# A change to a kernel

A Trainium2 kernel in raw Bass. Each change is traced through the code before it is run; then its result is given, and at the end why.

## The inputs

From the reference program:

~~~python
kernel_name = 'mk_flamingo_gated_d2_seqx_r4_8d3de0'
~~~

The reference program's inputs, by name, type and shape:

~~~text
x: float32 [16, 256, 256]
ctx_1024: float32 [16, 256, 256]
g_xattn: float32 [2]
g_ffn: float32 [2]
L0_xattn_Wq: float32 [256, 256]
L0_xattn_Wk: float32 [256, 256]
L0_xattn_Wv: float32 [256, 256]
L0_ffn_gate_w: float32 [32, 256]
L0_ffn_e_bias: float32 [32]
L0_ffn_up_w: float32 [32, 128, 256]
L0_ffn_down_w: float32 [32, 256, 128]
L0_ffn_shared_up_w: float32 [512, 256]
L0_ffn_shared_down_w: float32 [256, 512]
L1_xattn_wq: float32 [256, 256]
L1_xattn_bq: float32 [256]
L1_xattn_wk: float32 [256, 256]
L1_xattn_bk: float32 [256]
L1_xattn_wv: float32 [256, 256]
L1_xattn_bv: float32 [256]
L1_xattn_wo: float32 [256, 256]
L1_xattn_bo: float32 [256]
L1_ffn_W_fc: float32 [1024, 256]
L1_ffn_W_proj: float32 [256, 1024]
~~~

## The kernel

This version passes the check below. Parts that the changes do not touch are left out, as marked.

~~~python
from contextlib import ExitStack
import numpy as np
import concourse.bass as bass
from concourse import mybir
F32 = mybir.dt.float32
F16 = mybir.dt.float16
I32 = mybir.dt.int32
ALU = mybir.AluOpType
ACT = mybir.ActivationFunctionType
AX_X = mybir.AxisListType.X
P = 128
NB, SEQ, D = 16, 256, 256
DT = D // P
PAIR = 2
T = PAIR * SEQ
TT = T // P
GROUPS = NB // PAIR
EXPERTS, SHARED = 32, 4
CHUNKS = EXPERTS + SHARED
FC = 8
TOP_GROUPS, TOP_K = 4, 6
EXPERT_GROUPS = 8
ROUTED_SCALE = 2.5
HEADS, HD = 16, 16
STEPS, BETA, THRESHOLD = 5, 0.9, 1.0
EPS = 1e-5
SX = 16.0
SW = 256.0
SR = 8.0
SM = 16.0
SF = 1.0 / 16.0
# ... lines 32 to 37 stand in the diff
    at = 0
    for name, n in sizes:
# ... lines 40 to 60 left out
class Signal:
    def __init__(self, sem, events):
        self.sem = sem
        self.events = list(events)
    def at(self, g, event):
        return HEAD + g * len(self.events) + self.events.index(event) + 1
def wait(eng, sem, value):
    if not isinstance(value, int) or value > 0:
        eng.wait_ge(sem, value)
class Banks:
    def __init__(self, banks, full, read, steps):
        self.banks, self.full, self.read, self.steps = banks, full, read, list(steps)
# ... lines 73 to 78 left out
    def read_at(self, g, step, done=1):
# ... lines 80 to 101 left out
class Events:
    def __init__(self, sem, each=1):
        self.sem, self.each = sem, each
    def at(self, n, k=0):
        return n * self.each + k + 1
# ... lines 107 to 113 left out
        for _ in range(STEPS):
# ... lines 115 to 129 left out
def constants():
# ... lines 131 to 137 left out
    scale = scale_vec[None, :] ** (pos / np.float32(512.0))[:, None]
# ... lines 139 to 153 left out
    put("expert", np.tile(np.arange(EXPERTS), (P, 1)))
# ... lines 155 to 157 left out
def build(nc, x, ctx, gates, weights0, weights_r, weights1, consts, ebias, bqk, bv, x_mid, ct_mid, xs, ys, den_mid, out):
    with ExitStack() as whole:
        sem = lambda name: whole.enter_context(nc.semaphore(name))
        psum = [whole.enter_context(nc.psum_tensor(f"bank{b}", [P, 512], F32)) for b in range(8)]
        def sb(name, shape, dt=F32, to=whole):
            return to.enter_context(nc.sbuf_tensor(name, shape, dt))
# ... lines 164 to 170 stand in the diff
        tanh_g = sb("tanh_g", [P, 4])
        step_of = sb("step_of", [P, 4])
# ... lines 173 to 179 left out
        layer0 = whole.enter_context(ExitStack())
        w0_hi, w0_lo = (sb(f"w0_{n}", [P, WCOLS[0]], F16, layer0) for n in ("hi", "lo"))
        w_hi, w_lo = (w0_hi, w1_hi), (w0_lo, w1_lo)
        w_routed = sb("w_routed", [P, (EXPERTS + 1) * 2 * RCOLS], F16, layer0)
        cnt = sb("cnt", [P, EXPERTS], to=layer0)
        over = sb("over", [P, EXPERTS, T * GROUPS // TILE], to=layer0)
        tiles = [sb(f"tiles{n}", [P, 16 + EXPERTS], to=layer0) for n in range(2)]
        begun = sb("begun", [P, EXPERTS], to=layer0)
# ... lines 188 to 197 stand in the diff
        def weight(part, name, start, n):
            layer, at, _ = WEIGHTS[name]
# ... lines 200 to 209 left out
        tab_bank = psum[7]
        counted, tabled, tab_full, tab_in = (sem(f"t_{n}") for n in ("counted", "tabled", "tab_full", "tab_in"))
        tallied = sem("tallied")
        with ExitStack() as first:
            stage = sb("stage", [P, STAGES, STAGE[0]], to=first)
            block = first.enter_context(nc.Block())
            n = STAGE[0]
            @block.sync
            def _(sp):
                for t, src in ((table[:, :], consts), (bias_qk[:, :], bqk),
                               (bias_e[:, :], ebias.partition_broadcast(P)),
                               (bias_v[:, :], bv.partition_broadcast(P)),
                               (gate_in[:, :], gates.partition_broadcast(P))):
                    sp.dma_start(t, src).then_inc(consts_in, 16)
                for s in range(STAGES):
                    sp.dma_start(stage[:, s, :], weights0[:, s * n:(s + 1) * n]).then_inc(loaded[s], 16)
            @block.scalar
            def _(act):
                act.wait_ge(consts_in, 5 * 16)
                nc.scalar.activation(tanh_g[:, :], gate_in[:, :], ACT.Tanh).then_inc(tanh_done, 1)
                for s in range(STAGES):
                    act.wait_ge(loaded[s], 16)
                    nc.scalar.activation(w0_hi[:, s * n:(s + 1) * n], stage[:, s, :], ACT.Copy, scale=SW) \
                      .then_inc(rounded, 1)
            @block.vector
            def _(dve):
                nc.vector.memset(minus_half[:, :], -0.5).then_inc(setup_done, 1)
                dve.wait_ge(consts_in, 5 * 16)
                nc.vector.memset(ones16[:, :], 1.0)
                nc.vector.memset(zeros[:, :], 0.0)
                nc.vector.tensor_copy(tri16[:, :], const("tri"))
                nc.vector.tensor_copy(ident16[:, :], ident).then_inc(setup_done, 1)
                dve.wait_ge(tanh_done, 1)
                for k, undo in enumerate((1.0, 1 / SW, 1 / SW, 1 / STEPS)):
                    nc.vector.tensor_scalar(step_of[:, k:k + 1], tanh_g[:, k:k + 1], undo, None, ALU.mult) \
                      .then_inc(setup_done, 1)
                for s in range(STAGES):
                    dve.wait_ge(rounded, s + 1)
                    cols = slice(s * n, (s + 1) * n)
                    nc.vector.scalar_tensor_tensor(out=w0_lo[:, cols], in0=stage[:, s, :], scalar=SW,
                                                   in1=w0_hi[:, cols], op0=ALU.mult, op1=ALU.subtract) \
                      .then_inc(split, 1)
# ... lines 252 to 277 left out
        with ExitStack() as first:
            x_tok = [w1_lo[:, n * 2 * TT * D:(n + 1) * 2 * TT * D].bitcast(F32).rearrange("p (t d) -> p t d", t=TT)
# ... lines 280 to 286 left out
            var_eps, rstd, shift = ([sb(f"{n}_{k}", [P, TT], to=first) for k in range(2)]
                                    for n in ("var_eps", "rstd", "shift"))
            xt_hi, xt_lo = (sb(f"xt_{n}", [P, DT, T], F16, first) for n in ("hi", "lo"))
# ... lines 290 to 297 stand in the diff
            biased = sb("biased", [P, TT, EXPERTS], to=first)
            pair_hi = sb("pair_hi", [P, TT * EXPERT_GROUPS, 2], to=first)
# ... lines 300 to 304 left out
            g_mask = sb("g_mask", [P, TT, EXPERT_GROUPS], to=first)
            e_pad = sb("e_pad", [P, TT, EXPERTS + 2], to=first)
# ... lines 307 to 319 stand in the diff
            K_AT, X_AT, V_AT, Q_AT, S_AT, O_AT = 6, 10, 13, 19, 38, 46
# ... lines 321 to 327 stand in the diff
            ringm = Banks(psum[4:6], sem("a_mid_full"), [sem(f"a_mid_read{b}") for b in range(2)],
                          ["s0", "s1", "o0", "o1", "f_hi", "f_lo", "logits"])
            ringu = Banks(psum[6:8], sem("a_up_full"), [sem(f"a_up_read{b}") for b in range(2)],
                          ["up0", "up1", "up2", "up3", "rank"])
            x_in = [sem(f"a_x_in{r}") for r in range(4)]
            x_out = [sem(f"a_x_out{r}") for r in range(4)]
            ctx_in, ct_out = sem("a_ctx_in"), sem("a_ct_out")
            var_done, rsqrt, shifted, normed = ([Signal(sem(f"a_{n}{k}"), [0]) for k in range(2)]
                                                for n in ("var", "rsqrt", "shifted", "normed"))
            ctx_high, ctx_low = Signal(sem("a_ctx_high"), [0]), Signal(sem("a_ctx_low"), [0])
            x_high = Signal(sem("a_x_high"), ["x0", "x1"])
            turned = Signal(sem("a_turned"), [0])
# ... lines 340 to 346 stand in the diff
            down_done = Signal(sem("a_down_done"), range(SHARED))
            x_done = Signal(sem("a_x_done"), [0, 1])
# ... lines 349 to 352 left out
            block = first.enter_context(nc.Block())
# ... lines 354 to 363 left out
            def _(sp):
                def load_x(g):
                    wait(sp, x_out[g % 4], 16 * (g // 4))
# ... lines 367 to 398 left out
            def steps_pe(pe, g):
# ... lines 400 to 488 left out
                def rank():
# ... lines 490 to 493 left out
                    tts = slice(g * TT, (g + 1) * TT)
# ... lines 495 to 512 left out
            def _(pe):
                pe.wait_ge(preset, 1)
                turns(pe, steps_pe)
                for s in (f"up{SHARED - 1}", "rank"):
                    ringu.wait_read(pe, GROUPS - 1, s)
                wait(pe, tallied, GROUPS)
# ... lines 519 to 525 stand in the diff
            def steps_act(act, g):
                def high_ctx():
                    act.wait_ge(ctx_in, 16 * (g + 1))
# ... lines 529 to 531 left out
                    nc.scalar.activation(ct_hi, ctx_t[:, :, :], ACT.Copy, scale=SX).then_inc(ctx_high.sem, 1)
# ... lines 533 to 545 left out
                def normalise(k):
# ... lines 547 to 551 left out
                    for tt in range(TT):
                        ins = nc.scalar.activation(xn[k][:, tt, :], x_tok[g % 4][:, tt, :], ACT.Identity,
# ... lines 554 to 593 left out
            def _(act):
                def high_routed(e):
                    act.wait_ge(routed_in, 16 * (EXPERTS // AT_ONCE))
                    wait(act, routed_split, e)
                    nc.scalar.activation(routed_half(e, 0), raw(e), ACT.Copy, scale=SW).then_inc(routed_high, 1)
                turns(act, steps_act, [(LAST_STEP * e, high_routed, e) for e in range(EXPERTS)])
# ... lines 600 to 612 left out
            def steps_dve(dve, g):
# ... lines 614 to 616 left out
                def done(ins):
                    dve.drain()
# ... lines 619 to 682 left out
                def route_groups():
                    for tt in range(TT):
                        ins = V.max(top8[:, tt, :], g_pad[:, tt, :])
                    done(ins)
                    for tt in range(TT):
                        ins = V.match_replace(g_out[:, tt, :], top8[:, tt, :], g_pad[:, tt, :], -BIG)
                    done(ins)
                    done(V.tensor_scalar(g_mask[:, :, :], g_out[:, :, 0:EXPERT_GROUPS], -BIG, None, ALU.is_equal))
                    for tt in range(TT):
                        ins = V.tensor_tensor(e_pad[:, tt, 0:EXPERTS].rearrange("p (g f) -> p g f", f=4),
# ... lines 693 to 695 left out
                def route_experts():
                    for tt in range(TT):
                        ins = V.max(top8[:, tt, :], e_pad[:, tt, :])
                    done(ins)
                    for tt in range(TT):
                        ins = V.match_replace(e_out[:, tt, :], top8[:, tt, :], e_pad[:, tt, :], -BIG)
                    done(ins)
                def count_chosen():
# ... lines 704 to 709 left out
                    V.tensor_tensor(before[:, g + 1, :], before[:, g, :], tally[:, :], ALU.add).then_inc(tallied, 1)
                def find_slots():
# ... lines 712 to 718 left out
                    for tt in range(TT):
                        ins = V.max(slot8[:, tt, :], slot[:, tt, :])
# ... lines 721 to 723 left out
                    V.tensor_scalar(slot_row[p][:, :, :], slot8[:, :, 0:TOP_K], -1.0, None, ALU.add) \
                     .then_inc(slotted.sem, 1)
                def weigh():
                    done(V.scalar_tensor_tensor(out=chosen[:, :, :], in0=e_out[:, :, 0:EXPERTS], scalar=-BIG,
                                                in1=score[:, :, :], op0=ALU.is_equal, op1=ALU.mult))
                    done(V.tensor_reduce(total[:, :], chosen[:, :, :], AX_X, ALU.add))
# ... lines 730 to 744 stand in the diff
                     .then_inc(hid_lo_done.sem, 1)
                def add_shared(n):
                    dve.wait_ge(down_done.sem, down_done.at(g, SHARED - 1))
                    rows = xs_tok[:, 2 * n:2 * n + 2, :].rearrange("p t d -> p (t d)")
                    V.scalar_tensor_tensor(out=rows, in0=acc[n][:, :], scalar=step_of[:, 1:2], in1=rows,
                                           op0=ALU.mult, op1=ALU.add).then_inc(x_done.sem, 1)
# ... lines 751 to 763 left out
            def _(dve):
# ... lines 765 to 772 left out
                def count_tiles():
# ... lines 774 to 777 left out
                    dve.drain()
                    V.tensor_tensor(over[:, :, :], cnt[:, :].unsqueeze(2).to_broadcast([P, EXPERTS, T * GROUPS // TILE]),
                                    const("full").unsqueeze(1).to_broadcast([P, EXPERTS, T * GROUPS // TILE]), ALU.is_gt)
                    dve.drain()
                    V.tensor_reduce(tiles[0][:, 16:], over[:, :, :], AX_X, ALU.add)
                    dve.drain()
                    for n, s in enumerate((1, 2, 4, 8, 16)):
                        V.tensor_tensor(tiles[(n + 1) % 2][:, 16:], tiles[n % 2][:, 16:],
                                        tiles[n % 2][:, 16 - s:16 + EXPERTS - s], ALU.add)
                        dve.drain()
                    return tiles[1][:, 16:]
                def lay_out(ends):
                    V.tensor_scalar(begun[:, :], ends, const("tile")[:, 0:1], None, ALU.is_le)
                    V.scalar_tensor_tensor(out=bases[:, :], in0=ends, scalar=float(TILE), in1=cnt[:, :],
                                           op0=ALU.mult, op1=ALU.subtract)
                    dve.drain()
                    V.tensor_reduce(whose[:, :], begun[:, :], AX_X, ALU.add)
# ... lines 795 to 800 stand in the diff
                                           in1=mine[:, :], op0=ALU.add, op1=ALU.mult)
# ... lines 802 to 808 stand in the diff
                p = g % 2
                def power(k):
# ... lines 811 to 814 left out
                def turn_k():
# ... lines 816 to 818 left out
                    nc.gpsimd.tensor_tensor(rot["k"][:, 1, :], rot["k"][:, 1, :], rot["k"][:, 3, :], ALU.add) \
                      .then_inc(turned.sem, 1)
                def send(tt, k):
                    if (tt, k) == (0, 0):
# ... lines 823 to 838 stand in the diff
                turns(pool, steps_pool)
        with ExitStack() as second:
# ... lines 841 to 847 stand in the diff
            hid_hi, hid_lo = (sb(f"hid_tile_{n}", [P, NH, 2 * TILE], F16, second) for n in ("hi", "lo"))
            y = sb("y_tile", [P, NO, 2, D], to=second)
            stage1 = [sb(f"stage1_{n}", [P, STAGE[1]], to=second) for n in range(2)]
            PAIRS = TILES // 2
            LAG = 2
# ... lines 853 to 858 stand in the diff
            down_full, y_done = sem("t_down_full"), [sem(f"t_y_done{j}") for j in range(2)]
            loaded1 = [sem(f"t_weights1_loaded{n}") for n in range(2)]
            rounded1, split1 = sem("t_weights1_rounded"), sem("t_weights1_split")
            block = second.enter_context(nc.Block())
            def entries(eng, row, batch, sets, most):
                at = batch * BATCH_TILES
                eng.reg_load(sets[batch % 2], tab_row[0:1, row, at:at + BATCH_TILES])
                return [eng.snap(r, min_val=0, max_val=most) for r in sets[batch % 2]]
            @block.sync
            def _(sp):
                sets = [[sp.alloc_register(f"row{n}_{i}") for i in range(BATCH_TILES)] for n in range(2)]
                n1 = STAGE[1]
                for i in range(2):
                    sp.dma_start(stage1[i % 2][:, :], weights1[:, i * n1:(i + 1) * n1]).then_inc(loaded1[i % 2], 16)
                for r in range(3):
                    sp.wait_ge(sent[r], SENT * len(range(r, GROUPS, 3)))
                sp.wait_ge(tab_in, 1)
                row_of = []
                def store(tile):
                    sp.wait_ge(y_done[tile % 2], tile // 2 + 1)
                    sp.dma_start(ys[tile * TILE:(tile + 1) * TILE, :].rearrange("(p h) d -> p h d", p=P),
                                 y[:, tile % NO, :, :]).then_inc(stored[tile % NO], 16)
                for n in range(PAIRS + 6):
                    if n < PAIRS:
# ... lines 883 to 888 stand in the diff
                              .then_inc(rows_loaded[n % NR], 16)
                    if n >= 6:
                        for j in range(2):
                            store(2 * (n - 6) + j)
                    if n % 8 == 0 and 2 <= n // 8 + 1 < PIECES1:
                        i = n // 8 + 1
                        sp.wait_ge(split1, i - 1)
                        sp.dma_start(stage1[i % 2][:, :], weights1[:, i * n1:(i + 1) * n1]).then_inc(loaded1[i % 2], 16)
                for b in range(NO):
                    sp.wait_ge(stored[b], 16 * TILES // NO)
            @block.tensor
            def _(pe):
                sets = [[pe.alloc_register(f"col{n}_{i}") for i in range(BATCH_TILES)] for n in range(2)]
                pe.wait_ge(tab_in, 1)
                col_of = []
                def turn_rows(n):
                    pe.wait_ge(rows_loaded[n % NR], 32 * (n // NR + 1))
                    for j in range(2):
                        wait(pe, rows_turned[j], n)
                        bank = turn_bank[j][:, :].bitcast(F16)
                        for c in range(2 * DT):
                            for h in range(2):
                                mm = pe.transpose(bank[:, c * TILE + h * P:c * TILE + (h + 1) * P],
                                                  rows[n % NR][:, j, h, c * P:(c + 1) * P], ident16[:, :])
                        mm.then_inc(rows_full[j], 1)
                def up(n):
                    for j in range(2):
                        pe.wait_ge(rows_turned[j], n + 1)
                    wait(pe, relu_done, n - 1)
                    for j in range(2):
                        parts = [(w_routed[:, bass.ds(col_of[2 * n + j] + dt * P, P)],
                                  w_routed[:, bass.ds(col_of[2 * n + j] + (RCOLS + dt * P), P)],
# ... lines 921 to 923 left out
                def down(n):
                    pe.wait_ge(hid_lo_done, n + 1)
                    for j in range(2):
                        tile = 2 * n + j
                        wait(pe, y_done[tile % 2], (tile - NY) // 2 + 1)
                        b_hi = w_routed[:, bass.ds(col_of[tile] + DT * P, D)]
                        b_lo = w_routed[:, bass.ds(col_of[tile] + (RCOLS + DT * P), D)]
                        for h in range(2):
                            rows = slice(j * TILE + h * P, j * TILE + (h + 1) * P)
# ... lines 933 to 947 left out
            def _(act):
                n1 = STAGE[1]
                def turned_rows(n):
                    act.wait_ge(rows_full[0], n + 1)
                    wait(act, up_full, n - NX + 1)
                    nc.scalar.activation(xt[n % NX][:, 0, :, :].rearrange("p c t -> p (c t)"),
                                         turn_bank[0][:, :].bitcast(F16), ACT.Copy).then_inc(rows_turned[0], 1)
                turned_rows(0)
                for n in range(PAIRS + LAG):
                    if n + 1 < PAIRS:
                        turned_rows(n + 1)
                    if n < PAIRS:
                        act.wait_ge(up_full, n + 1)
                        wait(act, hid_done, n - 1)
                        nc.scalar.activation(relu[:, n % 2, :], up_bank[n % 2][:, :], ACT.Relu, scale=1 / (SX * SW)) \
                          .then_inc(relu_done, 1)
                    if 1 <= n <= PAIRS:
                        m = n - 1
                        act.wait_ge(hid_done, m + 1)
                        wait(act, down_full, 2 * (m - NH + 1))
                        nc.scalar.activation(hid_hi[:, m % NH, :], hid[:, m % 2, :], ACT.Copy).then_inc(hid_hi_done, 1)
                    if n >= LAG:
# ... lines 970 to 977 stand in the diff
                        nc.scalar.activation(w1_hi[:, i * n1:(i + 1) * n1], stage1[i % 2][:, :], ACT.Copy, scale=SW) \
                          .then_inc(rounded1, 1)
            @block.vector
            def _(dve):
                n1 = STAGE[1]
                def y_rows(step):
                    if step == 0:
# ... lines 985 to 987 left out
                        dve.drain()
                        V.tensor_tensor(y_slot[:, :, :], y_slot[:, :, :], rank1[:, :, :], ALU.add)
                        dve.drain()
# ... lines 991 to 993 left out
                    else:
                        dve.drain()
                        V.tensor_scalar(y_row[:, :, :], y_top[:, :, 0:TOP_K], -1.0, None, ALU.add).then_inc(y_row_in, 1)
                def turned_rows(n):
                    dve.wait_ge(rows_full[1], n + 1)
                    wait(dve, up_full, n - NX + 1)
# ... lines 1000 to 1002 left out
                for n in range(PAIRS + LAG):
                    if n + 1 < PAIRS:
                        turned_rows(n + 1)
                    if n < PAIRS:
                        dve.wait_ge(relu_done, n + 1)
                        wait(dve, hid_hi_done, n - 1)
                        wait(dve, hid_lo_done, n - 1)
                        V.tensor_tensor(hid[:, n % 2, :], relu[:, n % 2, :], relu[:, n % 2, :], ALU.mult).then_inc(hid_done, 1)
                    if 1 <= n <= PAIRS:
                        m = n - 1
                        dve.wait_ge(hid_hi_done, m + 1)
                        V.tensor_tensor(hid_lo[:, m % NH, :], hid[:, m % 2, :], hid_hi[:, m % NH, :], ALU.subtract) \
                         .then_inc(hid_lo_done, 1)
                    if n >= LAG:
# ... lines 1017 to 1024 stand in the diff
                        i = n // 8
                        dve.wait_ge(rounded1, i + 1)
# ... lines 1027 to 1038 stand in the diff
            moments, moments_f = (sb(f"moments1{n}", [P, TT, 2], to=second) for n in ("", "_f"))
            var_eps, rstd, shift = (sb(f"{n}1", [P, TT], to=second) for n in ("var_eps", "rstd", "shift"))
            var_eps_f, rstd_f, shift_f = (sb(f"{n}1_f", [P, PAIR], to=second) for n in ("var_eps", "rstd", "shift"))
            xt_hi, xt_lo = (sb(f"xt1_{n}", [P, DT, T], F16, second) for n in ("hi", "lo"))
# ... lines 1043 to 1046 left out
            ROLES = 3 * HD
# ... lines 1048 to 1058 left out
            hid_hi, hid_lo = (sb(f"hid1_{n}", [P, 2, 2 * SEQ], F16, second) for n in ("hi", "lo"))
            spikes = sb("spikes", [P, 2 * D], to=second)
            LEAST_DRIVE = spike_thresholds()
            heads, pairs = range(HEADS), range(HEADS // 2)
# ... lines 1063 to 1069 stand in the diff
            MAX_AT = TURN
            TURN_AT = MAX_AT + ROW
# ... lines 1072 to 1089 left out
            tail = Ring(psum[7:8], sem("c_tail_full"), [sem("c_tail_read")],
                        by_slot([(ROW * n + at, (n, s)) for n in range(NQ)
                                 for s, at in [("wo", WO_AT), ("f", F_AT)]
# ... lines 1093 to 1100 stand in the diff
            qk_high, qk_low = (Events(sem(f"c_qk_{n}"), 4) for n in ("high", "low"))
            values = Events(sem("c_values"), TT)
            stacked = [sem(f"c_stacked{r}") for r in range(NST)]
            STACKED = 12 * 16
            max_high, max_done = Events(sem("c_max_high")), Events(sem("c_max_done"))
            max_stacked = sem("c_max_stacked")
            mixing, mix_read = Events(sem("c_mixing"), HEADS // BATCH), Events(sem("c_mix_read"), 2)
            den_in, den_saved, inverse_in = sem("c_den_in"), sem("c_den_saved"), sem("c_inverse_in")
            inverted, att_done, att_high, att_low = (Events(sem(f"c_{n}")) for n in ("inverted", "att", "att_high", "att_low"))
            x_mixed, f_high = Events(sem("c_x_mixed")), Events(sem("c_f_high"))
            hid_done, hid_high, hid_low, down_done = (Events(sem(f"c_{n}"), UPS)
                                                      for n in ("hid", "hid_high", "hid_low", "down"))
            counted, fired = Events(sem("c_counted")), Events(sem("c_fired"))
            preset = sem("c_preset")
            block = second.enter_context(nc.Block())
# ... lines 1116 to 1175 left out
            def _(sp):
                sp.dma_start(ct[0][:, :, :, :].rearrange("p n d t -> p (n d t)"), ct_mid[0]).then_inc(ctx_in[0], 16)
                sp.dma_start(x_tok[0][:, :, :], x_mid[0]).then_inc(x_in[0], 16)
                turns(sp, steps_sp)
                for r in range(NXT):
                    sp.wait_ge(x_out[r], 16 * PAIR * len(range(r, GROUPS, NXT)))
# ... lines 1182 to 1308 left out
            def _(pe):
                turns(pe, steps_pe)
            def steps_act(act, g):
# ... lines 1312 to 1341 left out
                def exponents(n, j):
                    for h in (2 * j, 2 * j + 1):
# ... lines 1344 to 1346 left out
                        nc.scalar.activation(prob[:, h % NPR, :, :], seconds.bank((n, h))[:, :], ACT.Exp,
                                             scale=float(HD) ** -0.5).then_inc(seconds.reader((n, h)), 1)
# ... lines 1349 to 1359 left out
                def normalise_f(n):
# ... lines 1361 to 1363 left out
                    for k in range(2):
                        ins = nc.scalar.activation(xn_f[:, k, :], x_of(n)[:, k, :], ACT.Identity,
                                                   bias=shift_f[:, k:k + 1], scale=rstd_f[:, k:k + 1])
                    ins.then_inc(normed_f.sem, 1)
                def high_f(n):
                    tail.wait_full(act, (n, "f"))
                    nc.scalar.activation(xf_hi[:, :, :].rearrange("p d q -> p (d q)"), tail.bank((n, "f"))[:, :], ACT.Copy,
                                         scale=SX).then_inc(f_high.sem, 1)
                def rectify(n, i):
                    tail.wait_full(act, (n, f"up{i}"))
                    wait(act, hid_low.sem, hid_low.at(n, i) - 2)
                    nc.scalar.activation(hid[:, i % 2, :], tail.bank((n, f"up{i}"))[:, :], ACT.Relu,
                                         scale=SF ** 0.5 / (SX * SW)).then_inc(tail.reader((n, f"up{i}")), 1)
# ... lines 1377 to 1383 left out
                steps = ([(FRONT[f"k{m}"] + 1, biased, "k", m, 0, 2) for m in range(2)]
# ... lines 1385 to 1395 left out
            def _(act):
                turns(act, steps_act)
            V = nc.vector
            def steps_dve(dve, g):
                p = g % 2
                def moments_of(src, count, to, var, done):
                    for k in range(count):
                        V.bn_stats(stats[:, k, :], src[:, k, :])
                    dve.drain()
                    for k in range(count):
# ... lines 1406 to 1423 stand in the diff
                def shift_x():
                    dve.wait_ge(rsqrt.sem, rsqrt.at(g))
                    V.scalar_tensor_tensor(out=shift[:, :], in0=moments[:, :, 0], scalar=-1.0, in1=rstd[:, :],
                                           op0=ALU.mult, op1=ALU.mult).then_inc(shifted.sem, 1)
# ... lines 1428 to 1436 left out
                def add_bias_v(n):
# ... lines 1438 to 1440 left out
                    for half in range(2):
                        ins = V.scalar_tensor_tensor(
# ... lines 1443 to 1489 left out
                def low_f(n):
                    dve.wait_ge(f_high.sem, f_high.at(n))
                    V.scalar_tensor_tensor(out=xf_lo[:, :, :].rearrange("p d q -> p (d q)"), in0=tail.bank((n, "f"))[:, :],
                                           scalar=SX, in1=xf_hi[:, :, :].rearrange("p d q -> p (d q)"),
                                           op0=ALU.mult, op1=ALU.subtract).then_inc(tail.reader((n, "f")), 1)
# ... lines 1495 to 1498 left out
                def count(n):
                    dve.wait_ge(down_done.sem, down_done.at(n, UPS - 1))
                    V.tensor_scalar(spikes[:, :], acc[:, :], LEAST_DRIVE[0] * (SW * SF), None, ALU.is_ge)
                    for least in LEAST_DRIVE[1:]:
                        dve.drain()
                        ins = V.scalar_tensor_tensor(out=spikes[:, :], in0=acc[:, :], scalar=least * (SW * SF),
                                                     in1=spikes[:, :], op0=ALU.is_ge, op1=ALU.add)
                    ins.then_inc(counted.sem, 1)
                def add_spikes(n):
                    dve.wait_ge(counted.sem, counted.at(n))
# ... lines 1509 to 1516 stand in the diff
                         + [(FRONT[f"v{n}"] + 1, add_bias_v, n) for n in range(2)])
                for n, late in sequences(g):
                    steps += ([(MAX_AT + 2 * j + 1 + late, row_maxima, n, j) for j in pairs]
# ... lines 1520 to 1527 left out
            def _(dve):
                for t in k_stack:
                    ins = V.memset(t[:, :, :], SM)
                ins.then_inc(preset, 1)
                for t in v_one:
# ... lines 1533 to 1545 stand in the diff
                def power_f(n):
                    pool.wait_ge(var_f.sem, var_f.at(n))
                    nc.gpsimd.tensor_tensor(rstd_f[:, :], var_eps_f[:, :], minus_half[:, 0:PAIR], ALU.pow) \
# ... lines 1549 to 1555 stand in the diff
            @block.gpsimd
            def _(pool):
                for s in stored:
                    pool.wait_ge(s, 16 * TILES // len(stored))
# ... lines 1560 to 1568 stand in the diff
    from concourse.bass_utils import run_bass_kernel_spmd as _run
    a = {k: np.asarray(v) for k, v in inputs.items()}
    def tokens(v):
        return np.ascontiguousarray(v.reshape(GROUPS, TT, P, D).transpose(0, 2, 1, 3))
    def rows(w, cols=None):
# ... lines 1574 to 1605 left out
    arrays = {f"in_{k}": np.ascontiguousarray(v) for k, v in arrays.items()}
    nc = _bacc.Bacc("TRN2", target_bir_lowering=False, num_devices=1)
# ... lines 1608 to 1614 stand in the diff
    build(nc, *aps, x_mid, ct_mid, xs, ys, den_mid, out)
    r = _run(nc, [arrays], core_ids=[0])
    got = r.results[0]["out_x"]
    return got.reshape(GROUPS, P, TT, D).transpose(0, 2, 1, 3).reshape(NB, SEQ, D)
~~~

## The check

Each version is built for the chip and then run in the instruction-level simulator with its race detector on. The run must end, and the outputs must be finite and agree with the reference within bounds. A version can fail by a data race, a semaphore race, a deadlock, NaN or inf, wrong values, a read of memory that it has not written, or a refusal by the build. The simulator fills memory that was never written with NaN and refuses most reads of bytes that still belong to an earlier tile.

## Change 1, to the kernel above

~~~diff
--- before.py
+++ after.py
@@ -32,6 +32,7 @@
 BIG = 1.0e30
 TILE = 256
 TILES = 128
+ROW_COLS = 2 * D + 2 * EXPERTS
 ROOM = NB * SEQ + TILE
 WEIGHTS = {}
 def pack(part, sizes):
@@ -164,7 +165,6 @@
         w1_hi, w1_lo = (sb(f"w1_{n}", [P, WCOLS[1]], F16) for n in ("hi", "lo"))
         table = sb("table", [P, CCOLS])
         tri16, ones16, ident16 = (sb(f"{n}16", [P, P], F16) for n in ("tri", "ones", "ident"))
-        share = sb("share", [P, GROUPS * TT, TOP_K])
         y_row = sb("y_row", [P, GROUPS * TT, TOP_K], I32)
         minus_half = sb("minus_half", [P, TT])
         gate_in = sb("gate_in", [P, 4])
@@ -188,10 +188,10 @@
         whose = sb("whose", [P, 1], to=layer0)
         start_row = sb("start_row", [P, EXPERTS], to=layer0)
         mine = sb("mine", [P, EXPERTS], to=layer0)
-        tab = sb("tab", [P, 2], to=layer0)
-        tab_row = sb("tab_row", [1, 2, TILES], I32, layer0)
+        tab = sb("tab", [P, 3], to=layer0)
+        tab_row = sb("tab_row", [1, 3, TILES], I32, layer0)
         bases = sb("bases", [P, EXPERTS], to=layer0)
-        zeros = sb("zeros", [P, TILE * 2 * D // P], F16, layer0)
+        zeros = sb("zeros", [P, TILE * ROW_COLS // P], F16, layer0)
         mask = sb("mask", [P, GROUPS * TT, EXPERTS], F16, layer0)
         before = sb("before", [P, GROUPS + 1, EXPERTS], F16, layer0)
         rank1 = sb("rank1", [P, GROUPS * TT, EXPERTS], to=layer0)
@@ -290,8 +290,11 @@
             rot = {s: sb(f"rot_{s}", [P, 4, T], to=first) for s in "qk"}
             val = sb("val", [P, TT, D], to=first)
             sc = sb("sc", [P, PAIR, SEQ + P], to=first)
-            x_row = [w1_hi[:, n * 2 * TT * D:(n + 1) * 2 * TT * D].rearrange("p (t n d) -> p t n d", t=TT, n=2)
-                     for n in range(3)]
+            x_rows = [w1_hi[:, n * TT * ROW_COLS:(n + 1) * TT * ROW_COLS] for n in range(2)] \
+                + [sb("x_rows2", [P, TT * ROW_COLS], F16, first)[:, :]]
+            x_whole = [r.rearrange("p (t c) -> p t c", t=TT) for r in x_rows]
+            x_row = [r[:, :, 0:2 * D].rearrange("p t (n d) -> p t n d", n=2) for r in x_whole]
+            x_share = [r.bitcast(F32).rearrange("p (t c) -> p t c", t=TT)[:, :, D:D + EXPERTS] for r in x_rows]
             xf_hi, xf_lo = (sb(f"xf_{n}", [P, DT, T], F16, first) for n in ("hi", "lo"))
             expo = sb("expo", [P, TT, EXPERTS], to=first)
             score = sb("score", [P, TT, EXPERTS], to=first)
@@ -307,13 +310,11 @@
             e_out = sb("e_out", [P, TT, EXPERTS + 2], to=first)
             chosen = sb("chosen", [P, TT, EXPERTS], to=first)
             total = sb("total", [P, TT], to=first)
-            combine = sb("combine", [P, TT, EXPERTS], to=first)
             tally = sb("tally", [P, EXPERTS], to=first)
             base_row = sb("base_row", [P, TT, EXPERTS], to=first)
             slot = sb("slot", [P, TT, EXPERTS], to=first)
             slot8 = sb("slot8", [P, TT, 8], to=first)
             slot_row = [sb(f"slot_row{p}", [P, TT, TOP_K], I32, first) for p in range(2)]
-            picked = sb("picked", [P, TT, TOP_K, EXPERTS], to=first)
             hid = sb("hid", [P, 2, T], to=first)
             hid_hi, hid_lo = (sb(f"hid_{n}", [P, 2, T], F16, first) for n in ("hi", "lo"))
             TURN = 36
@@ -321,7 +322,7 @@
             NORM_AT, ROW_AT, F_AT, ROUTE_AT = 52, 61, 64, (74, 77, 80, 83, 86)
             LAST_STEP = 3
             UP_AT, UP_STEP, DOWN_LAG = 72, 5, 8
-            RANK_AT, SLOT_AT, WEIGH_AT, SEND_AT, X_OUT_AT = 88, 91, 97, 93, 99
+            RANK_AT, SLOT_AT, WEIGH_AT, SEND_AT, X_OUT_AT = 88, 91, 87, 93, 99
             acc = psum[0:2]
             ringf = Banks(psum[2:4], sem("a_front_full"), [sem(f"a_front_read{b}") for b in range(2)],
                           ["k0", "k1", "x0", "x1", "v0", "v1", "q0", "q1"])
@@ -340,7 +341,7 @@
             row_high, row_low = Signal(sem("a_row_high"), [0]), Signal(sem("a_row_low"), [0])
             scored = Signal(sem("a_scored"), [0])
             masked = Signal(sem("a_masked"), [0])
-            slotted = Signal(sem("a_slotted"), [0])
+            slotted, weighed = (Signal(sem(f"a_{n}"), [0]) for n in ("slotted", "weighed"))
             hid_done = Signal(sem("a_hid_done"), range(SHARED))
             hid_hi_done = Signal(sem("a_hid_hi_done"), range(SHARED))
             hid_lo_done = Signal(sem("a_hid_lo_done"), range(SHARED))
@@ -519,7 +520,7 @@
                 pe.matmul(tab_bank[:, 0:EXPERTS], ones16[:, :], before[:, GROUPS, :], start=True, stop=True) \
                   .then_inc(counted, 1)
                 pe.wait_ge(tabled, 1)
-                for n in range(2):
+                for n in range(3):
                     mm = pe.matmul(tab_bank[0:32, P + n * P:P + (n + 1) * P], tab[:, n:n + 1].to_broadcast([P, 32]), ident,
                                    start=True, stop=True)
                 mm.then_inc(tab_full, 1)
@@ -730,15 +731,8 @@
                     done(V.tensor_scalar(total[:, :], total[:, :], 1e-20, None, ALU.add))
                     done(V.reciprocal(total[:, :], total[:, :]))
                     done(V.tensor_scalar(total[:, :], total[:, :], ROUTED_SCALE, step_of[:, 1:2], ALU.mult, ALU.mult))
-                    V.tensor_tensor(combine[:, :, :], chosen[:, :, :],
-                                    total[:, :].unsqueeze(2).to_broadcast([P, TT, EXPERTS]), ALU.mult)
-                    done(V.tensor_tensor(picked[:, :, :, :],
-                                         slot[:, :, :].unsqueeze(2).to_broadcast([P, TT, TOP_K, EXPERTS]),
-                                         slot8[:, :, 0:TOP_K].unsqueeze(3).to_broadcast([P, TT, TOP_K, EXPERTS]),
-                                         ALU.is_equal))
-                    done(V.tensor_tensor(picked[:, :, :, :], picked[:, :, :, :],
-                                         combine[:, :, :].unsqueeze(2).to_broadcast([P, TT, TOP_K, EXPERTS]), ALU.mult))
-                    done(V.tensor_reduce(share[:, tts, :], picked[:, :, :, :], AX_X, ALU.add))
+                    V.tensor_tensor(x_share[g % 3], chosen[:, :, :],
+                                    total[:, :].unsqueeze(2).to_broadcast([P, TT, EXPERTS]), ALU.mult).then_inc(weighed.sem, 1)
                 def low(f):
                     dve.wait_ge(hid_hi_done.sem, hid_hi_done.at(g, f))
                     V.tensor_tensor(hid_lo[:, f % 2, :], hid[:, f % 2, :], hid_hi[:, f % 2, :], ALU.subtract) \
@@ -795,6 +789,7 @@
                     V.tensor_tensor(start_row[:, :], const("room"), bases[:, :], ALU.subtract)
                     dve.drain()
                     V.tensor_scalar(mine[:, :], const("expert"), whose[:, 0:1], None, ALU.is_equal)
+                    V.tensor_scalar(tab[:, 2:3], whose[:, :], float(EXPERTS - 1), None, ALU.min)
                     V.tensor_scalar(tab[:, 1:2], whose[:, :], float(EXPERTS - 1), float(2 * RCOLS), ALU.min, ALU.mult)
                     dve.drain()
                     V.scalar_tensor_tensor(out=start_row[:, :], in0=start_row[:, :], scalar=const("tile")[:, 1:2],
@@ -802,7 +797,7 @@
                     dve.drain()
                     V.tensor_reduce(tab[:, 0:1], start_row[:, :], AX_X, ALU.add).then_inc(tabled, 1)
                     dve.wait_ge(tab_full, 1)
-                    V.tensor_copy(tab_row[:, :, :].rearrange("p n t -> p (n t)"), tab_bank[0:1, P:3 * P]).then_inc(tab_in, 1)
+                    V.tensor_copy(tab_row[:, :, :].rearrange("p n t -> p (n t)"), tab_bank[0:1, P:4 * P]).then_inc(tab_in, 1)
                 turns(dve, steps_dve, [(LAST_STEP * e + 1, low_routed, e) for e in range(EXPERTS)])
                 lay_out(count_tiles())
             def steps_pool(pool, g):
@@ -823,16 +818,17 @@
                         if g == 0:
                             pool.wait_ge(zeros_in, 16 * EXPERTS)
                         pool.wait_ge(row_low.sem, row_low.at(g, 0))
+                        pool.wait_ge(weighed.sem, weighed.at(g, 0))
                         pool.wait_ge(slotted.sem, slotted.at(g, 0))
                     nc.gpsimd.indirect_dma_start(xs[:, :], bass.IndirectOffsetOnAxis(slot_row[p][:, tt, k:k + 1], axis=0),
-                                                 x_row[g % 3][:, tt, :, :].rearrange("p n d -> p (n d)"), None) \
+                                                 x_whole[g % 3][:, tt, :], None) \
                       .then_inc(sent[g % 3], 16)
                 return ([(2, power, 0), (K_AT + 7, turn_k), (NORM_AT + 2, power, 1)]
                         + [(SEND_AT + 5 * (tt * TOP_K + k) // 4, send, tt, k) for tt in range(TT) for k in range(TOP_K)])
             @block.gpsimd
             def _(pool):
                 for s in (*var_done, *rsqrt, *shifted, *normed, ctx_high, ctx_low, x_high, turned, row_high, row_low, scored, masked,
-                          slotted, hid_done, hid_hi_done, hid_lo_done, down_done, x_done):
+                          slotted, weighed, hid_done, hid_hi_done, hid_lo_done, down_done, x_done):
                     pool.sem_inc(s.sem, HEAD)
                 for s in (*ringf.read, *ringm.read, *ringu.read):
                     pool.sem_inc(s, HEAD)
@@ -841,7 +837,9 @@
             y_slot = sb("y_slot", [P, GROUPS * TT, EXPERTS], to=second)
             y_top = sb("y_top", [P, GROUPS * TT, 8], to=second)
             NR, NX, NH, NY, NO = 3, 3, 3, 4, 8
-            rows = [sb(f"row_tile{b}", [P, 2, 2, 2 * D], F16, second) for b in range(NR)]
+            rows = [sb(f"row_tile{b}", [P, 2, 2, ROW_COLS], F16, second) for b in range(NR)]
+            NS = 6
+            row_share = sb("row_share", [P, NS, 2, 2], to=second)
             xt = [sb(f"xt_tile{b}", [P, 2, 2 * DT, TILE], F16, second) for b in range(NX)]
             relu = sb("relu_tile", [P, 2, 2 * TILE], to=second)
             hid = sb("hid_tile", [P, 2, 2 * TILE], to=second)
@@ -853,6 +851,7 @@
             BATCH_TILES = 16
             up_bank, y_bank, turn_bank = psum[0:2], psum[2:6], psum[6:8]
             rows_loaded = [sem(f"t_rows_loaded{b}") for b in range(NR)]
+            shared_out = sem("t_shared_out")
             rows_full, rows_turned = ([sem(f"t_rows_{n}{j}") for j in range(2)] for n in ("full", "turned"))
             up_full, relu_done, hid_done = (sem(f"t_{n}") for n in ("up_full", "relu_done", "hid_done"))
             hid_hi_done, hid_lo_done = sem("t_hid_hi_done"), sem("t_hid_lo_done")
@@ -883,6 +882,7 @@
                         if 2 * n % BATCH_TILES == 0:
                             row_of += entries(sp, 0, 2 * n // BATCH_TILES, sets, EXPERTS * ROOM - TILE)
                         wait(sp, rows_full[1], n - NR + 1)
+                        wait(sp, shared_out, n - NR + 1)
                         for j in range(2):
                             sp.dma_start(rows[n % NR][:, j, :, :],
                                          xs[bass.ds(row_of[2 * n + j], TILE), :].rearrange("(p h) d -> p h d", h=2)) \
@@ -970,8 +970,11 @@
                         tile = 2 * (n - LAG)
                         act.wait_ge(down_full, tile + 1)
                         wait(act, stored[tile % NO], 16 * (tile // NO))
-                        nc.scalar.activation(y[:, tile % NO, :, :].rearrange("p h d -> p (h d)"), y_bank[tile % NY][:, :],
-                                             ACT.Copy).then_inc(y_done[0], 1)
+                        act.wait_ge(shared_out, tile // 2 + 1)
+                        for h in range(2):
+                            ins = nc.scalar.activation(y[:, tile % NO, h, :], y_bank[tile % NY][:, h * D:(h + 1) * D], ACT.Copy,
+                                                       scale=row_share[:, tile // 2 % NS, 0, h:h + 1])
+                        ins.then_inc(y_done[0], 1)
                     if n % 8 == 1 and n // 8 < PIECES1:
                         i = n // 8
                         act.wait_ge(loaded1[i % 2], i // 2 * 16 + 16)
@@ -1017,8 +1020,11 @@
                         tile = 2 * (n - LAG) + 1
                         dve.wait_ge(down_full, tile + 1)
                         wait(dve, stored[tile % NO], 16 * (tile // NO))
-                        V.tensor_copy(y[:, tile % NO, :, :].rearrange("p h d -> p (h d)"), y_bank[tile % NY][:, :]) \
-                         .then_inc(y_done[1], 1)
+                        dve.wait_ge(shared_out, tile // 2 + 1)
+                        for h in range(2):
+                            ins = V.tensor_scalar(y[:, tile % NO, h, :], y_bank[tile % NY][:, h * D:(h + 1) * D],
+                                                  row_share[:, tile // 2 % NS, 1, h:h + 1], None, ALU.mult)
+                        ins.then_inc(y_done[1], 1)
                     if 30 <= n < 36:
                         y_rows(n - 30)
                     if n % 8 == 2 and n // 8 < PIECES1:
@@ -1027,12 +1033,27 @@
                         V.scalar_tensor_tensor(out=w1_lo[:, i * n1:(i + 1) * n1], in0=stage1[i % 2][:, :], scalar=SW,
                                                in1=w1_hi[:, i * n1:(i + 1) * n1], op0=ALU.mult, op1=ALU.subtract) \
                          .then_inc(split1, 1)
+            @block.gpsimd
+            def _(pool):
+                sets = [[pool.alloc_register(f"expert{n}_{i}") for i in range(BATCH_TILES)] for n in range(2)]
+                pool.wait_ge(tab_in, 1)
+                expert_of = []
+                for n in range(PAIRS):
+                    if 2 * n % BATCH_TILES == 0:
+                        expert_of += entries(pool, 2, 2 * n // BATCH_TILES, sets, EXPERTS - 1)
+                    pool.wait_ge(rows_loaded[n % NR], 32 * (n // NR + 1))
+                    for j in range(2):
+                        wait(pool, y_done[j], n - NS + 1)
+                    for j in range(2):
+                        ins = nc.gpsimd.tensor_copy(row_share[:, n % NS, j, :].unsqueeze(2),
+                                                    rows[n % NR][:, j, :, :].bitcast(F32)
+                                                    [:, :, bass.ds(expert_of[2 * n + j] + D, 1)])
+                    ins.then_inc(shared_out, 1)
         layer0.close()
         with ExitStack() as second:
             NXT, NST, NPR, BATCH = 5, 3, 8, 4
             NQ = NB
             x_tok = [sb(f"x1_tok{r}", [P, TT, D], to=second) for r in range(NXT)]
-            y_in = sb("y_in", [P, TOP_K, TT, D], to=second)
             xn = sb("xn1", [P, TT, D], to=second)
             xn_f = sb("xn1_f", [P, PAIR, D], to=second)
             stats = sb("stats1", [P, TT, 6], to=second)
@@ -1063,7 +1084,6 @@
             UPS = FC // 2
             ROW = 16
             TURN = PAIR * ROW
-            MOE_AT = (0, 2, 4, 6, 8, 10)
             NORM_X = 11
             GATHER_AT = NORM_X + 2
             FRONT = {"k0": 4, "k1": 7, "x0": 19, "x1": 21, "q0": 23, "q1": 25, "v0": 27, "v1": 29}
@@ -1093,8 +1113,7 @@
                                  + [(f"up{i}", UP_AT + 2 * i) for i in range(UPS)]]))
             ctx_in = [sem(f"c_ctx_in{p}") for p in range(2)]
             x_in, x_out = ([sem(f"c_x_{n}{r}") for r in range(NXT)] for n in ("in", "out"))
-            y_got = [sem(f"c_y_got{k}") for k in range(TOP_K)]
-            moe = Events(sem("c_moe"), TOP_K)
+            y_added = [sem(f"c_y_added{tt}") for tt in range(TT)]
             var_done, rsqrt, shifted, normed = (Events(sem(f"c_{n}")) for n in ("var", "rsqrt", "shifted", "normed"))
             var_f, rsqrt_f, shifted_f, normed_f = (Events(sem(f"c_{n}_f")) for n in ("var", "rsqrt", "shifted", "normed"))
             x_high = Events(sem("c_x_high"), DT)
@@ -1406,18 +1425,9 @@
                         V.bn_aggr(to[:, k, :], stats[:, k, :])
                     dve.drain()
                     V.tensor_scalar(var[:, :], to[:, 0:count, 1], EPS, None, ALU.add).then_inc(done.sem, 1)
-                def add_routed(k):
-                    dve.wait_ge(y_got[k], 16 * TT * (g + 1))
-                    if k == 0:
-                        dve.wait_ge(x_in[g % NXT], 16 * (g // NXT + 1))
-                    dve.drain()
-                    for tt in range(TT):
-                        ins = V.scalar_tensor_tensor(out=x_tok[g % NXT][:, tt, :], in0=y_in[:, k, tt, :],
-                                                     scalar=share[:, g * TT + tt, k:k + 1], in1=x_tok[g % NXT][:, tt, :],
-                                                     op0=ALU.mult, op1=ALU.add)
-                    ins.then_inc(moe.sem, 1)
                 def moments_x():
-                    dve.wait_ge(moe.sem, moe.at(g, TOP_K - 1))
+                    for s in y_added:
+                        dve.wait_ge(s, 16 * TOP_K * (g + 1))
                     if g > 0:
                         dve.wait_ge(normed.sem, normed.at(g - 1))
                     moments_of(x_tok[g % NXT], TT, moments, var_eps, var_done)
@@ -1509,8 +1519,7 @@
                     V.scalar_tensor_tensor(out=x_of(n), in0=spikes[:, :].rearrange("p (q d) -> p q d", q=2),
                                            scalar=step_of[:, 3:4], in1=x_of(n), op0=ALU.mult, op1=ALU.add) \
                      .then_inc(fired.sem, 1)
-                steps = ([(MOE_AT[k], add_routed, k) for k in range(TOP_K)]
-                         + [(NORM_X, moments_x), (NORM_X + 4, shift_x)]
+                steps = ([(NORM_X, moments_x), (NORM_X + 4, shift_x)]
                          + [(FRONT[f"k{m}"] + 2, low_qk, m, 0) for m in range(2)]
                          + [(FRONT[f"x{dt}"] + 1, low_x, dt) for dt in range(DT)]
                          + [(FRONT[f"q{m}"] + 1.5, low_qk, m, 2) for m in range(2)]
@@ -1533,13 +1542,15 @@
                     ins = V.memset(t[:, :, :, HD:], 1.0)
                 ins.then_inc(preset, 1)
                 turns(dve, steps_dve)
+            def add_routed(pool, g, k, tt):
+                if k == 0:
+                    pool.wait_ge(x_in[g % NXT], 16 * (g // NXT + 1))
+                else:
+                    pool.wait_ge(y_added[tt], 16 * (TOP_K * g + k))
+                nc.gpsimd.indirect_dma_start(x_tok[g % NXT][:, tt, :], None, ys[:, :],
+                                             bass.IndirectOffsetOnAxis(y_row[:, g * TT + tt, k:k + 1], axis=0),
+                                             compute_op=ALU.add).then_inc(y_added[tt], 16)
             def steps_pool(pool, g):
-                def gather(g, k, tt):
-                    if tt == 0:
-                        wait(pool, moe.sem, moe.at(g - 1, k))
-                    nc.gpsimd.indirect_dma_start(y_in[:, k, tt, :], None, ys[:, :],
-                                                 bass.IndirectOffsetOnAxis(y_row[:, g * TT + tt, k:k + 1], axis=0)) \
-                      .then_inc(y_got[k], 16)
                 def power_x():
                     pool.wait_ge(var_done.sem, var_done.at(g))
                     nc.gpsimd.tensor_tensor(rstd[:, :], var_eps[:, :], minus_half[:, :], ALU.pow).then_inc(rsqrt.sem, 1)
@@ -1549,7 +1560,8 @@
                       .then_inc(rsqrt_f.sem, 1)
                 steps = [(NORM_X + 1, power_x)]
                 if g + 1 < GROUPS:
-                    steps += [(GATHER_AT + 3 * k + .75 * tt, gather, g + 1, k, tt) for k in range(TOP_K) for tt in range(TT)]
+                    steps += [(GATHER_AT + 3 * k + .75 * tt, add_routed, pool, g + 1, k, tt)
+                              for k in range(TOP_K) for tt in range(TT)]
                 for n, late in sequences(g):
                     steps += [(WO_AT + 2 + late, power_f, n)]
                 return steps
@@ -1560,9 +1572,7 @@
                 pool.wait_ge(y_row_in, 1)
                 for k in range(TOP_K):
                     for tt in range(TT):
-                        nc.gpsimd.indirect_dma_start(y_in[:, k, tt, :], None, ys[:, :],
-                                                     bass.IndirectOffsetOnAxis(y_row[:, tt, k:k + 1], axis=0)) \
-                          .then_inc(y_got[k], 16)
+                        add_routed(pool, 0, k, tt)
                 turns(pool, steps_pool)
 def kernel(**inputs):
     import concourse.bacc as _bacc
@@ -1608,7 +1618,7 @@
     aps = [nc.dram_tensor(k, v.shape, F32, kind="ExternalInput").ap() for k, v in arrays.items()]
     x_mid = nc.dram_tensor("x_mid", (GROUPS, P, TT, D), F32, kind="Internal").ap()
     ct_mid = nc.dram_tensor("ct_mid", (GROUPS, P, 2 * DT * T), F16, kind="Internal").ap()
-    xs = nc.dram_tensor("xs", (EXPERTS * ROOM, 2 * D), F16, kind="Internal").ap()
+    xs = nc.dram_tensor("xs", (EXPERTS * ROOM, ROW_COLS), F16, kind="Internal").ap()
     ys = nc.dram_tensor("ys", (TILES * TILE, D), F32, kind="Internal").ap()
     out = nc.dram_tensor("out_x", (GROUPS, P, TT, D), F32, kind="ExternalOutput").ap()
     den_mid = nc.dram_tensor("den_mid", (PAIR, 4, 4 * SEQ), F32, kind="Internal").ap()
~~~

### Trace

1. Diff in order.
   - `ROW_COLS` = 2·256 + 64 = 576.
   - `share` is dropped; `tab` and `tab_row` get a third entry; `zeros` grows to 1152 columns.
   - `x_row` becomes a view inside `x_rows`, with `x_whole` and `x_share` beside it. `combine` and `picked` go.
   - `WEIGH_AT` moves from 97 to 87; signal `weighed` is added.
   - There are three table matmuls, and `tab[:, 2:3]` is written. The copy reads `P:4 * P`.
   - `send` uses `x_whole`, with a wait on `weighed`.
   - Middle phase: wider `rows`, new `row_share` (NS = 6), `shared_out`, a Pool block, and scaled evacuation on ACT and DVE.
   - Last phase: `y_in`, `y_got`, `moe` go. Accumulating gathers add into `x_tok`, counted by `y_added`.

2. Row layout. One token row is 576 fp16, or 1152 bytes. A slot is 4·576 = 2304 fp16 columns, so slots 0 and 1 end at 4608 in `w1_hi`, inside the old extent 3·2048 = 6144. Slot 2 has its own tensor. The bitcast gives 1152 fp32 = 4 × 288, and `D:D + EXPERTS` = 256:288 is fp16 columns 512:576. Data columns 0:512 are disjoint from it.

3. Does `weigh` at 87 read anything not ready? It reads `e_out`, `score`, `total`, `step_of`. The last `ROUTE_AT` is 86, and `route_experts` ends in `done(ins)`. The exact assignment of routing steps is left out, but all five slots precede 87. The next group's routing starts at 36 + 74 = 110, so `score` is intact. The old formula multiplied by the same `total`; `slot` and `slot8` are no longer inputs, so running before `find_slots` at 91 breaks no printed read.

4. Can `x_share[g % 3]` be overwritten while group g-3 is being sent? The wait on `sent` for the data part is in left-out row steps near `ROW_AT` = 61; `row_low` on DVE precedes 87. Sends of g-3 lie at 93 to 121 of its clock, while this write lies at 108 + 87 = 195. The deciding wait is unseen, and nothing printed contradicts it. The new write itself is covered towards Pool by `pool.wait_ge(weighed.sem, weighed.at(g, 0))`, and `weighed` joins the HEAD loop, so group 0 waits for HEAD + 1.

5. Table. `whose` is written, and a drain stands before `tab[:, 2:3]` reads it. Two more drains precede the reduce that increments `tabled`. The matmul for n = 2 fills columns 384:512, exactly the end of the bank. `start=True` clears bits, not data, as the Trainium skill's PSUM page says, so the three outputs stand. The copy takes 3·128 = 384 values into `tab_row` [1, 3, 128].

6. Which share does a tile row need? Rows of expert e's room hold the token's whole 32-entry vector; the tile's expert selects column D + e. Starts are room + tile·256 - (ends·256 - count), so padding lies before the room's first token and comes from zeroed rows. `zeros` has 256·576/128 = 1152 columns to match; the zeroing DMA is left out. Unused tiles have `mine` all 0, hence start 0, in expert 0's zero area, and expert min(32, 31) = 31. Their share is 0 and finite.

7. Pool copy. `rows[n % NR][:, j, :, :]` is [P, 2, 576] fp16, bitcast [P, 2, 288]; the largest offset is 31 + 256 = 287, in bounds. The output is [P, 2, 1]. Both operands are SBUF, legal for GpSimd. DRAM row p·2 + h sits at partition p, half h; transposes place it at token h·128 + p, and `y[:, tile, h, :]` returns it to p·2 + h. `row_share[:, s, j, h]` matches. A core reads and writes only its own partitions, so the cross-core staleness of Pool does not apply.

8. Counts. n = 0: Pool waits `rows_loaded[0]` at 32, increments `shared_out` to 1. ACT at loop n = 2 handles tile 0 and waits 1; DVE handles tile 1 with the same wait. n = 3: SP waits `rows_full[1]` ≥ 1 and `shared_out` ≥ 1 before refilling `rows[0]`, so both readers are finished. n = 6: Pool waits `y_done[j]` ≥ 1 before slot 0 of `row_share`; both h instructions of pair 0 precede that increment. n = 63: Pool waits for 58, slot 3, last used by pair 57. `PAIRS` is 64, and ACT's last wait is 64.

9. Does that loop close a cycle? Pool n needs `y_done` of n-6; evacuation of n-6 needs Pool n-6. SP load n needs Pool n-3, and its store at n needs pair n-6. All point backwards; no cycle.

10. Operands: ACT Copy takes a [P, 1] fp32 `scale` in SBUF, and the skill allows per-partition pointers. DVE `tensor_scalar` reads one PSUM tensor and a pointer scalar. Each output is [P, 256].

11. Last phase, per tt. Group 0: k = 0 waits `x_in[0]` ≥ 16; k = 1 waits `y_added[tt]` ≥ 16; k = 5 waits 80. DVE waits 96. Every accumulate on the same bytes waits for the full previous count, which is what the DMA page demands. Accumulate is issued on GpSimd, the permitted queue.

12. Can k = 0 of group g+1 mix with k = 5 of g on one semaphore? It is issued at 13, after `power_x` at 12, which waits `var_done.at(g)`. DVE increments that only after `y_added` reached 96·(g + 1). The increments are therefore separated; at g = 3 the base is 384 and the next k = 1 wait is 16·25 = 400, exact.

13. Does Pool now block on `x_in` too early? It waits for x of g+1 at turn g, time 13; before, DVE waited at turn g+1, time 0, 19 units later. The SP load step is left out. It precedes group g+1's needs and reuses the slot of g-4. A cycle needs the load to depend on a `power_f` queued after 13; no printed line places one there. This stays open.

14. Removed waits: in `gather`, `moe` guarded `y_in`, which is gone; in `moments_x` it guarded `x_tok`, and the waits on `y_added` replace it. `x_in` before DVE's use of `x_tok` now arrives through Pool's wait and `y_added`. `x_tok[g % 5]` readers follow `moments_x`.

15. Space. First phase: -768 - 512 - 3072 + 4608 + 256 + 512 + 4 = +1028 bytes. Middle: -768 + 1536 + 96 + 256 + 516 = +1636 bytes. Last phase drops 24 KiB of `y_in`. The total cannot be formed. Semaphores: +6, -7.

16. Do fp32 shares travelling as fp16 make NaN patterns? Low halves can look like fp16 NaN, but the send and load are same-dtype copies, and PE reads only c·P up to column 512. Only the fp32 view computes on them.

17. Weighing: no fault follows from the printed lines. The riskiest new access is the chain of accumulating DMAs into `x_tok`, closed by `pool.wait_ge(y_added[tt], 16 * (TOP_K * g + k))` and `power_x` before it. What remains is Pool's earlier `x_in` wait and the space. The forecast is a pass.

Verdict before the run: it passes the check (chance of passing: 75 in 100).

### Result

The version produced NaN or inf.

~~~text
NonfiniteError: w1_hi has 26 nan elements, 0.03526475694444444%
~~~

## Trying a fix

73728 = 128 * 576: 26 / 73728 is the printed 0.0353%, so the refused access covers one `ROW_COLS`-wide row per partition of `w1_hi`, the source `x_whole[g % 3][:, tt, :]` in `send`. The change stores fp32 shares in fp16 columns 512:576, then sends the row as fp16. Six nonzero shares in each of 128 partitions give 768 low halves; about one in 32 has an all-ones fp16 exponent, near the 26 counted. Trace step 16 asked this and wrongly dismissed it: the check goes by the access dtype, even for a copy. The load from `xs` has the same slip. Both copies need fp32 views. Finite fp16 pairs never form an all-ones fp32 exponent, so x data stays finite. Declaring `xs` and `zeros` F32 at half width keeps every byte and avoids a cast.

~~~diff
--- before.py
+++ after.py
@@ -192,5 +192,5 @@
         tab_row = sb("tab_row", [1, 3, TILES], I32, layer0)
         bases = sb("bases", [P, EXPERTS], to=layer0)
-        zeros = sb("zeros", [P, TILE * ROW_COLS // P], F16, layer0)
+        zeros = sb("zeros", [P, TILE * ROW_COLS // 2 // P], to=layer0)
         mask = sb("mask", [P, GROUPS * TT, EXPERTS], F16, layer0)
         before = sb("before", [P, GROUPS + 1, EXPERTS], F16, layer0)
@@ -293,7 +293,8 @@
             x_rows = [w1_hi[:, n * TT * ROW_COLS:(n + 1) * TT * ROW_COLS] for n in range(2)] \
                 + [sb("x_rows2", [P, TT * ROW_COLS], F16, first)[:, :]]
-            x_whole = [r.rearrange("p (t c) -> p t c", t=TT) for r in x_rows]
-            x_row = [r[:, :, 0:2 * D].rearrange("p t (n d) -> p t n d", n=2) for r in x_whole]
-            x_share = [r.bitcast(F32).rearrange("p (t c) -> p t c", t=TT)[:, :, D:D + EXPERTS] for r in x_rows]
+            x_whole = [r.bitcast(F32).rearrange("p (t c) -> p t c", t=TT) for r in x_rows]
+            x_row = [r.rearrange("p (t c) -> p t c", t=TT)[:, :, 0:2 * D].rearrange("p t (n d) -> p t n d", n=2)
+                     for r in x_rows]
+            x_share = [r[:, :, D:D + EXPERTS] for r in x_whole]
             xf_hi, xf_lo = (sb(f"xf_{n}", [P, DT, T], F16, first) for n in ("hi", "lo"))
             expo = sb("expo", [P, TT, EXPERTS], to=first)
@@ -885,5 +886,5 @@
                         wait(sp, shared_out, n - NR + 1)
                         for j in range(2):
-                            sp.dma_start(rows[n % NR][:, j, :, :],
+                            sp.dma_start(rows[n % NR][:, j, :, :].bitcast(F32),
                                          xs[bass.ds(row_of[2 * n + j], TILE), :].rearrange("(p h) d -> p h d", h=2)) \
                               .then_inc(rows_loaded[n % NR], 16)
@@ -1619,5 +1620,5 @@
     x_mid = nc.dram_tensor("x_mid", (GROUPS, P, TT, D), F32, kind="Internal").ap()
     ct_mid = nc.dram_tensor("ct_mid", (GROUPS, P, 2 * DT * T), F16, kind="Internal").ap()
-    xs = nc.dram_tensor("xs", (EXPERTS * ROOM, ROW_COLS), F16, kind="Internal").ap()
+    xs = nc.dram_tensor("xs", (EXPERTS * ROOM, ROW_COLS // 2), F32, kind="Internal").ap()
     ys = nc.dram_tensor("ys", (TILES * TILE, D), F32, kind="Internal").ap()
     out = nc.dram_tensor("out_x", (GROUPS, P, TT, D), F32, kind="ExternalOutput").ap()
~~~

Send, load and `xs` become fp32 with 288 elements per row, so share bits are checked as finite fp32 values. `zeros` has 576 fp32 columns, the same 2304 bytes; no space, count or semaphore changes. The zeroing DMA is left out and likely takes its shapes from `xs` and `zeros`; a fixed width or fp16 view there would fail the build. The middle and last phases have not shown their results yet, so a hidden fault is possible. A pass is likelier. Chance of passing: 77 in 100.

The patched version passed the check.

The run confirms the cause and that the left-out zeroing DMA fits the new shapes, which the forecast called likely; the patched version was not run on a chip. The same bytes move and no arithmetic, wait or count changes, so the patch only quiets the check. Nothing of the change is given up. The send stopped first, so the load from `xs` was never shown failing, and its hunk was not tested alone.

## Why change 1 failed

The deciding rule is that the source of a DMA is tested for finiteness in the dtype of its access, even in a DMA that only copies. It is inferred from the message and from the passing run. Before the change the F16 rows held only fp16 data, so the stored values and the type of every access agreed.

The bytes moved are unchanged, so the patch satisfies the check and cures no arithmetic fault. On the chip, the Trainium skill's DMA page makes a cast depend on differing source and destination dtypes; both were F16, a plain copy.

The trace in hindsight. Step 16 went wrong. It asked the right question and granted that "Low halves can look like fp16 NaN", then closed it because "the send and load are same-dtype copies". That argument shows that the bytes survive on the chip. It does not show that the check accepts them, and the check lists NaN or inf among its failures without limiting it to operands of arithmetic. Assumed without checking was that only arithmetic operands are tested.

The printed code was enough to see the danger: `x_whole[g % 3][:, tt, :]` is an F16 operand over the fp32 bytes of `x_share`, and with that many arbitrary low halves in a send an all-ones exponent is nearly certain in the first group.

Step 17 repeats the miss. It ranks the accumulating DMAs as the riskiest access and leaves the mixed-dtype row out of what remains open. The patched version passes with those DMAs, the earlier `x_in` wait and the space as they were. The byte counts of step 15 and the semaphore values of steps 8, 11 and 12 recount correctly.

To carry over. When a change packs fp32 values into an F16 buffer, list every operand that reads those bytes under the F16 type, DMA sources included, and ask whether the simulator would see NaN there. Typing the shared row F32 is safe for finite fp16 pairs, while the reverse is not.
